# A change to a kernel

A Trainium2 kernel in raw Bass. Each change is traced through the code before it is run; then its result is given, and at the end why.

## The kernel

This version passes the check below. Lines that stand in the diff are not repeated here, as marked.

~~~python
from contextlib import ExitStack
import concourse.bass as bass
from concourse import mybir
F32 = mybir.dt.float32
F32R = mybir.dt.float32r
I32 = mybir.dt.int32
U8 = mybir.dt.uint8
ALU = mybir.AluOpType
ACT = mybir.ActivationFunctionType
P = 128
G = 4
HEADS = 8
EPS = 1e-5
# ... lines 14 to 22 stand in the diff
    eng.wait_ge(sem, value)
def hold_for(eng, sem, value, passed):
    if isinstance(value, int):
        return wait(eng, sem, value)
    eng.wait_ge(sem, value)
    eng.sem_inc(passed, 1)
def graph_layer(nc, x, adj, ln1_g, ln1_b, ln2_g, ln2_b, Wq, bq, Wk, bk, Wv, bv, Wo, bo, W1, b1, W2, b2, out):
    B, S, H = x.shape
    FF = W1.shape[1]
    NG = B // G
    D = H // HEADS
    KC = H // P
    FC = FF // P
    R = P // D
    TOK = G * P
    SCALE = float(D) ** -0.5
    assert S == P and D == 32 and TOK == BANK_COLS and KC == 2
    with ExitStack() as ctx:
        def sb(name, shape, dt=F32):
            return ctx.enter_context(nc.sbuf_tensor(name, shape, dt))
        def sem(name):
            return ctx.enter_context(nc.semaphore(name))
        ps = ctx.enter_context(nc.psum_tensor("ps", [P, 8, BANK_COLS], F32))
        w_hi = sb("w_hi", [P, 4, KC, H], F32R)
        w_lo = sb("w_lo", [P, 4, KC, H], F32R)
        w1_hi = sb("w1_hi", [P, KC, FF], F32R)
        w1_lo = sb("w1_lo", [P, KC, FF], F32R)
        w2_hi = sb("w2_hi", [P, FC, H], F32R)
        w2_lo = sb("w2_lo", [P, FC, H], F32R)
        stage_a = sb("stage_a", [P, 4, KC, H])
        stage_b = sb("stage_b", [P, KC, FF])
        stage_c = sb("stage_c", [P, FC, H])
        g1c, b1c, g2c, b2c = (sb(n, [P, KC]) for n in ("g1c", "b1c", "g2c", "b2c"))
        bqkv = sb("bqkv", [P, 3, KC])
        bff = sb("bff", [P, FC])
        qkv_bias = sb("qkv_bias", [P, 3, KC])
        ff_bias = sb("ff_bias", [P, FC])
        v_bias_wide = sb("v_bias_wide", [P, KC, P])
        bo_row = sb("bo_row", [P, H])
        b2_row = sb("b2_row", [P, H])
        o_bias_row = sb("o_bias_row", [P, H])
        ident = sb("ident", [P, P])
        x_in = sb("x_in", [P, G, H])
        adj_in = sb("adj_in", [P, G, S], U8)
        mask = sb("mask", [P, G, S])
        x_res = sb("x_res", [P, G, H])
        x_hat = sb("x_hat", [P, G, H])
        xT_hi = sb("xT_hi", [P, KC, TOK], F32R)
        xT_lo = sb("xT_lo", [P, KC, TOK], F32R)
# ... lines 72 to 84 stand in the diff
        x2 = sb("x2", [P, G, H])
        x2_res = sb("x2_res", [P, G, H])
        x2_hat = sb("x2_hat", [P, G, H])
        x2T_hi = sb("x2T_hi", [P, KC, TOK], F32R)
        x2T_lo = sb("x2T_lo", [P, KC, TOK], F32R)
        h_f32 = sb("h_f32", [P, 2, TOK])
        h_hi = sb("h_hi", [P, FC, TOK], F32R)
        h_lo = sb("h_lo", [P, FC, TOK], F32R)
        y_out = sb("y_out", [P, G, H])
        st = [sb(f"st{n}", [P, G, 6]) for n in (1, 2)]
# ... lines 95 to 103 stand in the diff
        ident_ready, bias_mm, bias_ready, wide_ready, orow_mm, orow_ready, w_ready, fold = (
            sem(n) for n in ("ident_ready", "bias_mm", "bias_ready", "wide_ready", "orow_mm", "orow_ready",
                             "w_ready", "fold"))
        pe_xT, pe_qk, pe_v, pe_score, pe_pT, pe_pv, pe_wo, pe_x2T, pe_w1, pe_w2 = (
            sem(n) for n in ("pe_xT", "pe_qk", "pe_v", "pe_score", "pe_pT", "pe_pv", "pe_wo", "pe_x2T",
                             "pe_w1", "pe_w2"))
        xT_hi_ok, qk_ok, exp_ok, x2T_hi_ok, h_f32_ok, h_hi_ok, pT_a_ok, oT_hi_ok = (
            sem(n) for n in ("xT_hi_ok", "qk_ok", "exp_ok", "x2T_hi_ok", "h_f32_ok", "h_hi_ok", "pT_a_ok",
                             "oT_hi_ok"))
        xT_lo_ok, v_ok, max_ok, neg_max_ok, inv_ok, x2T_lo_ok, h_lo_ok, pT_b_ok, oT_lo_ok, x2_ok, y_ok = (
            sem(n) for n in ("xT_lo_ok", "v_ok", "max_ok", "neg_max_ok", "inv_ok", "x2T_lo_ok", "h_lo_ok",
                             "pT_b_ok", "oT_lo_ok", "x2_ok", "y_ok"))
        stats_ok = [sem(f"stats{n}_ok") for n in (1, 2)]
        mv_ok = [sem(f"mv{n}_ok") for n in (1, 2)]
        rs_step = [sem(f"rs_step{n}") for n in (1, 2)]
        prob_n_ok, x_hat_ok, x_res_ok, x2_res_ok, x2_hat_ok, mask_ok = (
            sem(n) for n in ("prob_n_ok", "x_hat_ok", "x_res_ok", "x2_res_ok", "x2_hat_ok", "mask_ok"))
        pool_passed, dve_passed = sem("pool_passed"), sem("dve_passed")
        block = ctx.enter_context(nc.Block())
        @block.sync
        def _(sp):
            def load_group(i, first_graph):
                wait(sp, x_hat_ok, i * G)
                wait(sp, x_res_ok, i * G)
                wait(sp, mask_ok, i)
                sp.dma_start(x_in[:, :, :], x[bass.ds(first_graph, G)].rearrange("g p d -> p g d")).then_inc(x_loaded, 16)
                sp.dma_start(adj_in[:, :, :], adj[bass.ds(first_graph, G)].rearrange("g p d -> p g d")).then_inc(adj_loaded, 16)
            def store_group(m, first_graph):
                for j in range(G):
                    wait(sp, y_ok, 1 + m * G + (j + 1))
                    sp.dma_start(out[bass.ds(first_graph + j, 1)].rearrange("g p d -> p (g d)"),
                                 y_out[:, j, :]).then_inc(y_stored, 16)
            sp.sem_inc(y_stored, 1)
            sp.sem_inc(y_ok, 1)
            for n, w in enumerate((Wq, Wk, Wv, Wo)):
                sp.dma_start(stage_a[:, n, :, :], w.rearrange("(c p) n -> p c n", p=P)).then_inc(wa_in, 16)
            load_group(0, 0)
            sp.dma_start(stage_b[:, :, :], W1.rearrange("(c p) n -> p c n", p=P)).then_inc(wb_in, 16)
            sp.dma_start(stage_c[:, :, :], W2.rearrange("(c p) n -> p c n", p=P)).then_inc(wc_in, 16)
            load_group(1, G)
            with sp.Fori(1, NG - 1) as i:
                ahead = sp.snap(i * G + G)
                behind = [sp.snap(i * G - G + j) for j in range(G)]
                load_group(i + 1, ahead)
                for j in range(G):
                    sp.wait_ge(y_ok, 1 + i * G - G + (j + 1))
                    sp.dma_start(out[bass.ds(behind[j], 1)].rearrange("g p d -> p (g d)"),
                                 y_out[:, j, :]).then_inc(y_stored, 16)
            store_group(NG - 2, (NG - 2) * G)
            store_group(NG - 1, (NG - 1) * G)
            sp.wait_ge(y_stored, 1 + 16 * B)
        @block.tensor
        def _(pe):
            def split_mm(dst, pairs):
                passes = [p for sh, sl, mh, ml in pairs for p in ((sh, mh), (sh, ml), (sl, mh))]
                for n, (s, m) in enumerate(passes):
                    last = pe.matmul(dst, s, m, start=(n == 0), stop=(n == len(passes) - 1))
                return last
            def transpose_group(src, done):
                for c in range(KC):
# ... lines 164 to 170 stand in the diff
                wait(pe, xT_lo_ok, i * KC + KC)
                for n in range(2):
                    for c in range(KC):
                        cols = slice(c * P, (c + 1) * P)
# ... lines 175 to 183 stand in the diff
                              for k in range(KC)]).then_inc(pe_v, 1)
# ... lines 185 to 190 stand in the diff
                        part = slice(r * D, (r + 1) * D)
                        last = pe.matmul(ps[:, r, c * P:(c + 1) * P], qT[part, c, rows], kT[part, c, rows],
                                         start=True, stop=True)
                last.then_inc(pe_score, 1)
# ... lines 195 to 207 stand in the diff
                wait(pe, pT_b_ok, i * G + (j + 1))
                for c in range(KC):
                    for r in range(R):
                        h = c * R + r
                        last = pe.matmul(ps[r * D:(r + 1) * D, TA, c * P:(c + 1) * P], v_sb[:, j, h * D:(h + 1) * D],
                                         pT[:, h, :], start=True, stop=True)
                last.then_inc(pe_pv, 1)
            def project(i, j):
                wait(pe, oT_hi_ok, i * G + (j + 1))
                wait(pe, oT_lo_ok, i * G + (j + 1))
# ... lines 218 to 237 stand in the diff
                rows = slice(j * P, (j + 1) * P)
                passes = [p for f in range(FC) for p in ((h_hi[:, f, rows], w2_hi[:, f, :]),
                                                         (h_hi[:, f, rows], w2_lo[:, f, :]),
                                                         (h_lo[:, f, rows], w2_hi[:, f, :]))]
                first, end = {None: (0, 3 * FC), 0: (0, 3 * FC // 2), 1: (3 * FC // 2, 3 * FC)}[half]
                if first == 0:
                    wait(pe, h_hi_ok, m * FC + FC)
                    wait(pe, h_lo_ok, m * FC + FC)
                    wait(pe, y_ok, 1 + m * G + j)
                for n in range(first, end):
# ... lines 248 to 281 stand in the diff
                for c in range(KC):
                    for k in range(KC):
                        pe.matmul(ps[:, 0, n * KC + c:n * KC + c + 1], stage_a[:, n, k, c * P:(c + 1) * P],
                                  b1c[:, k:k + 1], start=(k == 0), stop=(k == KC - 1))
            pe.wait_ge(wb_in, 16)
            for f in range(FC):
                for k in range(KC):
                    last = pe.matmul(ps[:, 0, 8 + f:9 + f], stage_b[:, k, f * P:(f + 1) * P], b2c[:, k:k + 1],
                                     start=(k == 0), stop=(k == KC - 1))
            last.then_inc(bias_mm, 1)
            pe.wait_ge(wide_ready, 1)
            for k in range(KC):
                last = pe.matmul(ps[:, 1, 0:H], v_bias_wide[:, k, :], stage_a[:, 3, k, :], start=(k == 0), stop=(k == KC - 1))
# ... lines 295 to 306 stand in the diff
        def _(act):
            def copy_T(i, hi, mm_done, done):
                for c in range(KC):
                    wait(act, mm_done, i * KC + (c + 1))
                    act.copy(hi[:, c, :], ps[:, TA + c, :]).then_inc(done, 1)
            def q_k(i):
                for n, dst in enumerate((qT, kT)):
                    for c in range(KC):
                        wait(act, pe_qk, i * 4 + (n * KC + c + 1))
                        act.activation(dst[:, c, :], ps[:, n * KC + c, :], ACT.Identity, bias=qkv_bias[:, n, c:c + 1],
                                       scale=(SCALE, 1.0)[n]).then_inc(qk_ok, 1)
            def exps(i, j):
# ... lines 319 to 326 stand in the diff
                act.copy(pT[:, 0:R, :], ps[:, TA, :].rearrange("p (h q) -> p h q", h=R)).then_inc(pT_a_ok, 1)
            def attn_hi(i, j):
# ... lines 329 to 346 stand in the diff
                for j in range(G):
                    probs_T(i, j)
                    if j + 1 < G:
                        exps(i, j + 1)
                    attn_hi(i, j)
            for t, src in ((g1c[:, :], ln1_g), (b1c[:, :], ln1_b), (g2c[:, :], ln2_g), (b2c[:, :], ln2_b), (bqkv[:, 0, :], bq),
                           (bqkv[:, 1, :], bk), (bqkv[:, 2, :], bv), (bff[:, :], b1)):
                act.dma_start(t, src.rearrange("(c p) -> p c", p=P), allow_slow_non_contiguous=True).then_inc(vec_in, 16)
            act.dma_start(bo_row[:, :], bo.partition_broadcast(P)).then_inc(vec_in, 16)
            act.dma_start(b2_row[:, :], b2.partition_broadcast(P)).then_inc(vec_in, 16)
            act.wait_ge(bias_ready, 3)
# ... lines 358 to 363 stand in the diff
            def stats(ln, i, j, src):
# ... lines 365 to 390 stand in the diff
                    dve.tensor_tensor(lo[:, c, :], ps[:, TA + c, :], hi[:, c, :], ALU.subtract).then_inc(done, 1)
            def values(i):
                for j, bank in enumerate((WA, WB, TA, TB)):
                    wait(dve, pe_v, i * G + (j + 1))
                    dve.tensor_copy(v_sb[:, j, :], ps[:, bank, 0:H]).then_inc(v_ok, 1)
            def maxima(i, j):
                if j == 0:
                    wait(dve, mask_ok, i + 1)
                hold_for(dve, pe_score, i * G + (j + 1), dve_passed)
# ... lines 400 to 414 stand in the diff
            def attn_lo(i, j):
                wait(dve, oT_hi_ok, i * G + (j + 1))
                dve.tensor_tensor(oT_lo[:, :, :], ps[:, TA, 0:KC * P].rearrange("p (c q) -> p c q", c=KC),
                                  oT_hi[:, :, :], ALU.subtract).then_inc(oT_lo_ok, 1)
            def residual(i, j):
                wait(dve, pe_wo, i * G + (j + 1))
                if j == 0:
                    wait(dve, x_res_ok, i * G + G)
                    wait(dve, x2_hat_ok, i * G)
                    wait(dve, x2_res_ok, i * G)
# ... lines 425 to 435 stand in the diff
                wait(dve, y_stored, 1 + m * G * 16)
                dve.tensor_tensor(y_out[:, j, :], ps[:, WB, 0:H], x2_res[:, j, :], ALU.add).then_inc(y_ok, 1)
            def ln1_stats(i, j):
                if j == 0:
# ... lines 440 to 474 stand in the diff
                for k in range(KC):
                    dve.tensor_scalar(w_hi[:, n, k, :], stage_a[:, n, k, :], g1c[:, k:k + 1], None, ALU.mult).then_inc(fold, 1)
            dve.tensor_copy(w_hi[:, 3, :, :], stage_a[:, 3, :, :]).then_inc(fold, 1)
            dve.wait_ge(fold, 7)
            for n in range(3):
                for k in range(KC):
                    dve.scalar_tensor_tensor(out=w_lo[:, n, k, :], in0=stage_a[:, n, k, :], scalar=g1c[:, k:k + 1],
                                             in1=w_hi[:, n, k, :], op0=ALU.mult, op1=ALU.subtract).then_inc(w_ready, 1)
            dve.tensor_tensor(w_lo[:, 3, :, :], stage_a[:, 3, :, :], w_hi[:, 3, :, :], ALU.subtract).then_inc(w_ready, 1)
            dve.wait_ge(bias_mm, 1)
            dve.tensor_tensor(qkv_bias[:, :, :], ps[:, 0, 0:3 * KC].rearrange("p (n c) -> p n c", n=3), bqkv[:, :, :],
                              ALU.add).then_inc(bias_ready, 1)
            dve.tensor_tensor(ff_bias[:, :], ps[:, 0, 8:8 + FC], bff[:, :], ALU.add).then_inc(bias_ready, 1)
            dve.wait_ge(bias_ready, 2)
            dve.tensor_scalar(qkv_bias[:, 0, :], qkv_bias[:, 0, :], SCALE, None, ALU.mult).then_inc(bias_ready, 1)
            dve.tensor_copy(v_bias_wide[:, :, :], qkv_bias[:, 2, :].unsqueeze(2).broadcast_to([P, KC, P])).then_inc(wide_ready, 1)
            dve.wait_ge(orow_mm, 1)
            dve.tensor_tensor(o_bias_row[:, :], ps[:, 1, 0:H], bo_row[:, :], ALU.add).then_inc(orow_ready, 1)
            dve.wait_ge(wb_in, 16)
            for k in range(KC):
                dve.tensor_scalar(w1_hi[:, k, :], stage_b[:, k, :], g2c[:, k:k + 1], None, ALU.mult).then_inc(fold, 1)
            dve.wait_ge(wc_in, 16)
            for k in range(2):
                half = slice(k * FC // 2, (k + 1) * FC // 2)
                dve.tensor_copy(w2_hi[:, half, :], stage_c[:, half, :]).then_inc(fold, 1)
            dve.wait_ge(fold, 11)
            for k in range(KC):
                dve.scalar_tensor_tensor(out=w1_lo[:, k, :], in0=stage_b[:, k, :], scalar=g2c[:, k:k + 1],
                                         in1=w1_hi[:, k, :], op0=ALU.mult, op1=ALU.subtract).then_inc(w_ready, 1)
# ... lines 504 to 514 stand in the diff
        @block.gpsimd
        def _(pool):
            def hold(sem, value):
                hold_for(pool, sem, value, pool_passed)
            def make_mask(i):
                hold(adj_loaded, (i + 1) * 16)
                hold(max_ok, i * G * KC)
                nc.gpsimd.tensor_scalar(mask[:, :, :], adj_in[:, :, :], MASKED, -MASKED, ALU.mult, ALU.add).then_inc(mask_ok, 1)
            def apply_ln(ln, i, dst, src, done):
                hold(rs_step[ln], (i + 1) * RS_STEPS)
                for j in range(G):
                    nc.gpsimd.tensor_scalar(dst[:, j, :], src[:, j, :], neg_mu[ln][:, j:j + 1], rstd[ln][:, j:j + 1],
                                            ALU.add, ALU.mult).then_inc(done, 1)
            def ln1(i):
                hold(pe_xT, i * KC)
                apply_ln(0, i, x_hat, x_in, x_hat_ok)
            def add_o_bias(i, j):
# ... lines 532 to 557 stand in the diff
                hold(pe_x2T, i * KC)
                apply_ln(1, i, x2_hat, x2, x2_hat_ok)
            nc.gpsimd.memset(ident[:, :], 0.0).then_inc(ident_ready, 1)
            pool.wait_ge(ident_ready, 1)
            nc.gpsimd.affine_select(out=ident[:, :], in_=ident[:, :], compare_op=ALU.not_equal, fill=1.0, base=0,
                                    pattern=[[-1, P]], channel_multiplier=1).then_inc(ident_ready, 1)
            ln1(0)
            make_mask(0)
            pool.wait_ge(orow_ready, 1)
            for j in range(G):
                add_o_bias(0, j)
            body(0, True)
            with pool.Fori(1, NG - 1) as i:
                body(i, True)
            body(NG - 1, False)
_INS = ["x", "adj"] + ["L0_gnn_" + n for n in ("ln1_g", "ln1_b", "ln2_g", "ln2_b", "Wq", "bq", "Wk", "bk", "Wv", "bv",
                                               "Wo", "bo", "W1", "b1", "W2", "b2")]
def kernel(**inputs):
    import numpy as _np
    import concourse.bacc as _bacc
    from concourse import mybir as _mybir
    from concourse.bass_utils import run_bass_kernel_spmd as _run
    nc = _bacc.Bacc("TRN2", target_bir_lowering=False, num_devices=1)
    arrays, args = {}, []
    for name in _INS:
        a = _np.ascontiguousarray(inputs[name])
        arrays[f"in_{name}"] = a
        args.append(nc.dram_tensor(f"in_{name}", a.shape, _mybir.dt.from_np(a.dtype), kind="ExternalInput").ap())
    out = nc.dram_tensor("out_0", arrays["in_x"].shape, _mybir.dt.float32, kind="ExternalOutput").ap()
    graph_layer(nc, *args, out)
    r = _run(nc, [arrays], core_ids=[0])
    return r.results[0]["out_0"]
~~~

## The check

Each version is built for the chip and then run in the instruction-level simulator with its race detector on. The run must end, and the outputs must be finite and agree with the reference within bounds. A version can fail by a data race, a semaphore race, a deadlock, NaN or inf, wrong values, a read of memory that it has not written, or a refusal by the build. The simulator fills memory that was never written with NaN and refuses most reads of bytes that still belong to an earlier tile.

## Change 1, to the kernel above

~~~diff
--- before.py
+++ after.py
@@ -14,9 +14,11 @@
 MASKED = 1e30
 RSQRT_GUESS = 1597463007.0
 NEWTON = 3
+RS_PARTS = 1 + NEWTON
 RS_STEPS = 5 + 3 * NEWTON
 BANK_COLS = 512
 TA, TB, WA, WB = 4, 5, 6, 7
+UP_BANKS = (WA, WB, TA, TB)
 def wait(eng, sem, value):
     if isinstance(value, int) and value <= 0:
         return
@@ -72,13 +74,13 @@
         qT = sb("qT", [P, KC, TOK])
         kT = sb("kT", [P, KC, TOK])
         v_sb = sb("v_sb", [P, G, H])
-        masked = sb("masked", [P, HEADS, S])
-        row_max = sb("row_max", [P, HEADS])
-        neg_max = sb("neg_max", [P, HEADS])
-        prob = sb("prob", [P, HEADS, S])
-        row_sum = sb("row_sum", [P, HEADS])
-        inv_sum = sb("inv_sum", [P, HEADS])
-        prob_n = sb("prob_n", [P, HEADS, S])
+        masked = sb("masked", [P, 2, HEADS, S])
+        row_max = sb("row_max", [P, 2, HEADS])
+        neg_max = sb("neg_max", [P, 2, HEADS])
+        prob = sb("prob", [P, 2, HEADS, S])
+        row_sum = sb("row_sum", [P, 2, HEADS])
+        inv_sum = sb("inv_sum", [P, 2, HEADS])
+        prob_n = sb("prob_n", [P, 2, HEADS, S])
         pT = sb("pT", [P, HEADS, S])
         oT_hi = sb("oT_hi", [P, KC, P], F32R)
         oT_lo = sb("oT_lo", [P, KC, P], F32R)
@@ -95,9 +97,7 @@
         mv = [sb(f"mv{n}", [P, G, 2]) for n in (1, 2)]
         neg_mu = [sb(f"neg_mu{n}", [P, G]) for n in (1, 2)]
         rstd = [sb(f"rstd{n}", [P, G]) for n in (1, 2)]
-        var_eps = sb("var_eps", [P, G])
-        neg_half = sb("neg_half", [P, G])
-        nt = sb("nt", [P, G])
+        rs_tmp = [[sb(f"rs_{t}{n}", [P, G]) for t in ("var_eps", "neg_half", "a")] for n in (1, 2)]
         half_bits = sb("half_bits", [P, G], I32)
         wa_in, wb_in, wc_in, vec_in = (sem(n) for n in ("wa_in", "wb_in", "wc_in", "vec_in"))
         x_loaded, adj_loaded, y_stored = (sem(n) for n in ("x_loaded", "adj_loaded", "y_stored"))
@@ -164,7 +164,7 @@
                     for j in range(G):
                         last = pe.transpose(ps[:, TA + c, j * P:(j + 1) * P], src[:, j, c * P:(c + 1) * P], ident[:, :])
                     last.then_inc(done, 1)
-            def qkv(i):
+            def q_k(i):
                 wait(pe, x_hat_ok, i * G + G)
                 transpose_group(x_hat, pe_xT)
                 wait(pe, xT_hi_ok, i * KC + KC)
@@ -175,9 +175,13 @@
                         split_mm(ps[:, n * KC + c, :],
                                  [(w_hi[:, n, k, cols], w_lo[:, n, k, cols], xT_hi[:, k, :], xT_lo[:, k, :])
                                   for k in range(KC)]).then_inc(pe_qk, 1)
+            def values(i):
                 wait(pe, x2_ok, i * G)
                 wait(pe, y_ok, 1 + i * G - G)
                 for j, bank in enumerate((WA, WB, TA, TB)):
+                    if j == 2 and not isinstance(i, int):
+                        wait(pe, x2T_hi_ok, i * KC)
+                        wait(pe, x2T_lo_ok, i * KC)
                     rows = slice(j * P, (j + 1) * P)
                     split_mm(ps[:, bank, 0:H],
                              [(xT_hi[:, k, rows], xT_lo[:, k, rows], w_hi[:, 2, k, :], w_lo[:, 2, k, :])
@@ -185,6 +189,8 @@
             def scores(i, j):
                 if j == 0:
                     wait(pe, qk_ok, i * 4 + 4)
+                else:
+                    wait(pe, max_ok, i * G * KC + j * KC)
                 rows = slice(j * P, (j + 1) * P)
                 for c in range(KC):
                     for r in range(R):
@@ -195,13 +201,15 @@
             def transpose_probs(i, j):
                 if j == 0:
                     wait(pe, v_ok, i * G + G)
+                    if not isinstance(i, int):
+                        wait(pe, h_hi_ok, i * FC)
                 else:
                     wait(pe, oT_hi_ok, i * G + j)
                     wait(pe, oT_lo_ok, i * G + j)
                 for c in range(KC):
                     wait(pe, prob_n_ok, i * G * KC + (j * KC + c + 1))
                     for r in range(R):
-                        last = pe.transpose(ps[:, TA + c, r * P:(r + 1) * P], prob_n[:, c * R + r, :], ident[:, :])
+                        last = pe.transpose(ps[:, TA + c, r * P:(r + 1) * P], prob_n[:, j % 2, c * R + r, :], ident[:, :])
                     last.then_inc(pe_pT, 1)
             def attend(i, j):
                 wait(pe, pT_a_ok, i * G + (j + 1))
@@ -218,20 +226,18 @@
                 wait(pe, x2_ok, i * G + j)
                 split_mm(ps[:, WA, 0:H], [(oT_hi[:, k, :], oT_lo[:, k, :], w_hi[:, 3, k, :], w_lo[:, 3, k, :])
                                           for k in range(KC)]).then_inc(pe_wo, 1)
-            def mlp_up(m):
+            def mlp_transpose(m):
                 wait(pe, x2_hat_ok, m * G + G)
-                wait(pe, v_ok, m * G + 2 * G if not last_mlp[0] else NG * G)
                 transpose_group(x2_hat, pe_x2T)
+            def mlp_up(m, v_read):
                 wait(pe, x2T_hi_ok, m * KC + KC)
                 wait(pe, x2T_lo_ok, m * KC + KC)
-                if last_mlp[0]:
-                    wait(pe, x2_ok, NG * G)
-                    wait(pe, y_ok, 1 + (NG - 1) * G)
+                wait(pe, v_ok, v_read)
                 for f in range(FC):
                     cols = slice(f * P, (f + 1) * P)
-                    if f >= 2:
-                        wait(pe, h_hi_ok, m * FC + (f - 1))
-                    split_mm(ps[:, WA + f % 2, :],
+                    if f >= 4:
+                        wait(pe, h_hi_ok, m * FC + (f - 3))
+                    split_mm(ps[:, UP_BANKS[f % 4], :],
                              [(w1_hi[:, k, cols], w1_lo[:, k, cols], x2T_hi[:, k, :], x2T_lo[:, k, :])
                               for k in range(KC)]).then_inc(pe_w1, 1)
             def mlp_down(m, j, half=None):
@@ -248,34 +254,28 @@
                     last = pe.matmul(ps[:, WB, 0:H], *passes[n], start=(n == 0), stop=(n == 3 * FC - 1))
                 if end == 3 * FC:
                     last.then_inc(pe_w2, 1)
-            last_mlp = [False]
             def body(i, with_mlp):
                 m = i - 1
-                down = (lambda j, half=None: mlp_down(m, j, half)) if with_mlp else (lambda j, half=None: None)
-                qkv(i)
+                q_k(i)
+                if with_mlp:
+                    mlp_transpose(m)
+                values(i)
                 scores(i, 0)
                 if with_mlp:
-                    mlp_up(m)
-                transpose_probs(i, 0)
+                    mlp_up(m, i * G + G)
                 scores(i, 1)
-                attend(i, 0)
-                down(0)
-                transpose_probs(i, 1)
-                scores(i, 2)
-                project(i, 0)
-                attend(i, 1)
-                down(1)
-                transpose_probs(i, 2)
-                scores(i, 3)
-                project(i, 1)
-                attend(i, 2)
-                down(2)
-                transpose_probs(i, 3)
-                project(i, 2)
-                down(3, 0)
-                attend(i, 3)
-                down(3, 1)
-                project(i, 3)
+                for j in range(G):
+                    transpose_probs(i, j)
+                    if j >= 1:
+                        project(i, j - 1)
+                    if with_mlp:
+                        mlp_down(m, j, 0 if j == G - 1 else None)
+                    attend(i, j)
+                    if with_mlp and j == G - 1:
+                        mlp_down(m, j, 1)
+                    if j + 2 < G:
+                        scores(i, j + 2)
+                project(i, G - 1)
             pe.wait_ge(wa_in, 64)
             pe.wait_ge(vec_in, 16 * 10)
             for n in range(3):
@@ -295,12 +295,15 @@
             last.then_inc(orow_mm, 1)
             pe.wait_ge(ident_ready, 2)
             pe.wait_ge(orow_ready, 1)
-            pe.wait_ge(w_ready, 12)
+            pe.wait_ge(w_ready, 7)
             body(0, False)
+            pe.wait_ge(w_ready, 11)
             with pe.Fori(1, NG) as i:
                 body(i, True)
-            last_mlp[0] = True
-            mlp_up(NG - 1)
+            pe.wait_ge(x2_ok, NG * G)
+            pe.wait_ge(y_ok, 1 + (NG - 1) * G)
+            mlp_transpose(NG - 1)
+            mlp_up(NG - 1, NG * G)
             for j in range(G):
                 mlp_down(NG - 1, j)
         @block.scalar
@@ -319,8 +322,8 @@
                 for c in range(KC):
                     wait(act, neg_max_ok, i * G * KC + (j * KC + c + 1))
                     for h in range(c * R, (c + 1) * R):
-                        last = act.activation(prob[:, h, :], masked[:, h, :], ACT.Exp, bias=neg_max[:, h:h + 1],
-                                              accum_out=row_sum[:, h:h + 1])
+                        last = act.activation(prob[:, j % 2, h, :], masked[:, j % 2, h, :], ACT.Exp,
+                                              bias=neg_max[:, j % 2, h:h + 1], accum_out=row_sum[:, j % 2, h:h + 1])
                     last.then_inc(exp_ok, 1)
             def probs_T(i, j):
                 wait(act, pe_pT, i * G * KC + (j * KC + 1))
@@ -329,18 +332,19 @@
                 wait(act, pe_pv, i * G + (j + 1))
                 act.copy(oT_hi[:, :, :], ps[:, TA, 0:KC * P].rearrange("p (c q) -> p c q", c=KC)).then_inc(oT_hi_ok, 1)
             def gelus(m):
-                copy_T(m, x2T_hi, pe_x2T, x2T_hi_ok)
                 for f in range(FC):
                     wait(act, pe_w1, m * FC + (f + 1))
                     if f >= 2:
                         wait(act, h_lo_ok, m * FC + (f - 1))
-                    act.activation(h_f32[:, f % 2, :], ps[:, WA + f % 2, :], ACT.Gelu,
+                    act.activation(h_f32[:, f % 2, :], ps[:, UP_BANKS[f % 4], :], ACT.Gelu,
                                    bias=ff_bias[:, f:f + 1]).then_inc(h_f32_ok, 1)
-                    act.activation(h_hi[:, f, :], ps[:, WA + f % 2, :], ACT.Gelu,
+                    act.activation(h_hi[:, f, :], ps[:, UP_BANKS[f % 4], :], ACT.Gelu,
                                    bias=ff_bias[:, f:f + 1]).then_inc(h_hi_ok, 1)
             def body(i, with_mlp):
                 copy_T(i, xT_hi, pe_xT, xT_hi_ok)
                 q_k(i)
+                if with_mlp:
+                    copy_T(i - 1, x2T_hi, pe_x2T, x2T_hi_ok)
                 exps(i, 0)
                 if with_mlp:
                     gelus(i - 1)
@@ -358,6 +362,7 @@
             body(0, False)
             with act.Fori(1, NG) as i:
                 body(i, True)
+            copy_T(NG - 1, x2T_hi, pe_x2T, x2T_hi_ok)
             gelus(NG - 1)
         @block.vector
         def _(dve):
@@ -365,26 +370,26 @@
                 dve.bn_stats(st[ln][:, j, :], src[:, j, :]).then_inc(stats_ok[ln], 1)
                 hold_for(dve, stats_ok[ln], i * G + (j + 1), dve_passed)
                 dve.bn_aggr(mv[ln][:, j, :], st[ln][:, j, :]).then_inc(mv_ok[ln], 1)
-            def rsqrt_var(ln, i):
-                wait(dve, mv_ok[ln], i * G + G)
-                step = [0]
+            def rsqrt_var(ln, i, part):
+                step = [0 if part == 0 else 5 + 3 * (part - 1)]
                 def link(ins):
                     step[0] += 1
                     ins.then_inc(rs_step[ln], 1)
                     wait(dve, rs_step[ln], i * RS_STEPS + step[0])
-                y = rstd[ln]
-                dve.tensor_scalar(neg_mu[ln][:, :], mv[ln][:, :, 0], -1.0, None, ALU.mult).then_inc(rs_step[ln], 1)
-                step[0] += 1
-                link(dve.tensor_scalar(var_eps[:, :], mv[ln][:, :, 1], EPS, None, ALU.add))
-                link(dve.tensor_scalar(half_bits[:, :], var_eps[:, :].bitcast(I32), 1, None, ALU.logical_shift_right))
-                link(dve.tensor_scalar(y[:, :].bitcast(I32), half_bits[:, :], -1.0, RSQRT_GUESS, ALU.mult, ALU.add))
-                link(dve.tensor_scalar(neg_half[:, :], var_eps[:, :], -0.5, None, ALU.mult))
-                for _ in range(NEWTON):
-                    link(dve.tensor_tensor(nt[:, :], y[:, :], y[:, :], ALU.mult))
-                    link(dve.tensor_tensor(var_eps[:, :], nt[:, :], neg_half[:, :], ALU.mult))
-                    link(dve.scalar_tensor_tensor(out=y[:, :], in0=var_eps[:, :], scalar=1.5, in1=y[:, :],
+                y, (ve, nh, a) = rstd[ln], rs_tmp[ln]
+                if part == 0:
+                    wait(dve, mv_ok[ln], i * G + G)
+                    dve.tensor_scalar(neg_mu[ln][:, :], mv[ln][:, :, 0], -1.0, None, ALU.mult).then_inc(rs_step[ln], 1)
+                    step[0] += 1
+                    link(dve.tensor_scalar(ve[:, :], mv[ln][:, :, 1], EPS, None, ALU.add))
+                    link(dve.tensor_scalar(half_bits[:, :], ve[:, :].bitcast(I32), 1, None, ALU.logical_shift_right))
+                    link(dve.tensor_scalar(y[:, :].bitcast(I32), half_bits[:, :], -1.0, RSQRT_GUESS, ALU.mult, ALU.add))
+                    link(dve.tensor_scalar(nh[:, :], ve[:, :], -0.5, None, ALU.mult))
+                else:
+                    link(dve.tensor_tensor(a[:, :], y[:, :], y[:, :], ALU.mult))
+                    link(dve.tensor_tensor(a[:, :], a[:, :], nh[:, :], ALU.mult))
+                    link(dve.scalar_tensor_tensor(out=y[:, :], in0=a[:, :], scalar=1.5, in1=y[:, :],
                                                   op0=ALU.add, op1=ALU.mult))
-                assert step[0] == RS_STEPS
             def lo_T(i, lo, hi, hi_ok, done):
                 for c in range(KC):
                     wait(dve, hi_ok, i * KC + (c + 1))
@@ -400,15 +405,16 @@
                 for c in range(KC):
                     for r in range(R):
                         h = c * R + r
-                        last = dve.tensor_tensor_reduce(masked[:, h, :], ps[:, r, c * P:(c + 1) * P], mask[:, j, :],
-                                                        1.0, -3.0e38, ALU.add, ALU.max, row_max[:, h:h + 1])
+                        last = dve.tensor_tensor_reduce(masked[:, j % 2, h, :], ps[:, r, c * P:(c + 1) * P], mask[:, j, :],
+                                                        1.0, -3.0e38, ALU.add, ALU.max, row_max[:, j % 2, h:h + 1])
                     last.then_inc(max_ok, 1)
                     wait(dve, max_ok, i * G * KC + (j * KC + c + 1))
-                    dve.tensor_scalar(neg_max[:, c * R:(c + 1) * R], row_max[:, c * R:(c + 1) * R], -1.0, None,
+                    dve.tensor_scalar(neg_max[:, j % 2, c * R:(c + 1) * R], row_max[:, j % 2, c * R:(c + 1) * R], -1.0, None,
                                       ALU.mult).then_inc(neg_max_ok, 1)
-            def inverse(i, j):
-                wait(dve, exp_ok, i * G * KC + (j * KC + KC))
-                dve.reciprocal(inv_sum[:, :], row_sum[:, :]).then_inc(inv_ok, 1)
+            def inverse(i, j, c):
+                wait(dve, exp_ok, i * G * KC + (j * KC + c + 1))
+                hs = slice(c * R, (c + 1) * R)
+                dve.reciprocal(inv_sum[:, j % 2, hs], row_sum[:, j % 2, hs]).then_inc(inv_ok, 1)
             def probs_T(i, j):
                 wait(dve, pe_pT, i * G * KC + (j * KC + KC))
                 dve.tensor_copy(pT[:, R:2 * R, :], ps[:, TB, :].rearrange("p (h q) -> p h q", h=R)).then_inc(pT_b_ok, 1)
@@ -425,11 +431,11 @@
                 dve.tensor_tensor(x2[:, j, :], ps[:, WA, 0:H], x_res[:, j, :], ALU.add).then_inc(x2_ok, 1)
                 wait(dve, x2_ok, i * G + (j + 1))
                 stats(1, i, j, x2)
-            def gelu_lo(m):
-                lo_T(m, x2T_lo, x2T_hi, x2T_hi_ok, x2T_lo_ok)
+            def gelu_lo(m, meanwhile=lambda f: None):
                 for f in range(FC):
                     wait(dve, h_hi_ok, m * FC + (f + 1))
                     dve.tensor_tensor(h_lo[:, f, :], h_f32[:, f % 2, :], h_hi[:, f, :], ALU.subtract).then_inc(h_lo_ok, 1)
+                    meanwhile(f)
             def finish(m, j):
                 wait(dve, pe_w2, m * G + (j + 1))
                 wait(dve, x2_res_ok, m * G + (j + 1))
@@ -440,35 +446,49 @@
                     wait(dve, x_loaded, (i + 1) * 16)
                     wait(dve, x_hat_ok, i * G)
                 stats(0, i, j, x_in)
+            def next_ln1(i, f):
+                if f < G:
+                    ln1_stats(i + 1, f)
+                else:
+                    rsqrt_var(0, i + 1, f - G)
             def body(i, with_mlp, with_next):
                 m = i - 1
                 lo_T(i, xT_lo, xT_hi, xT_hi_ok, xT_lo_ok)
+                if with_mlp:
+                    for part in range(RS_PARTS):
+                        rsqrt_var(1, m, part)
+                    lo_T(m, x2T_lo, x2T_hi, x2T_hi_ok, x2T_lo_ok)
                 values(i)
                 maxima(i, 0)
-                inverse(i, 0)
+                for c in range(KC):
+                    inverse(i, 0, c)
+                meanwhile = (lambda f: next_ln1(i, f)) if with_next else (lambda f: None)
                 if with_mlp:
-                    gelu_lo(m)
+                    gelu_lo(m, meanwhile)
+                else:
+                    for f in range(FC):
+                        meanwhile(f)
+                maxima(i, 1)
                 for j in range(G):
                     probs_T(i, j)
-                    if j + 1 < G:
-                        maxima(i, j + 1)
-                    attn_lo(i, j)
-                    if j + 1 < G:
-                        inverse(i, j + 1)
                     if j >= 1:
                         residual(i, j - 1)
-                    if with_mlp:
+                    if j + 1 < G:
+                        inverse(i, j + 1, 0)
+                    if with_mlp and j < G - 1:
                         finish(m, j)
-                    if with_next and j < 2:
-                        ln1_stats(i + 1, 2 * j)
-                        ln1_stats(i + 1, 2 * j + 1)
-                    if with_next and j == 2:
-                        rsqrt_var(0, i + 1)
+                    if j + 1 < G:
+                        inverse(i, j + 1, 1)
+                    attn_lo(i, j)
+                    if with_mlp and j == G - 1:
+                        finish(m, j)
+                    if j + 2 < G:
+                        maxima(i, j + 2)
                 residual(i, G - 1)
-                rsqrt_var(1, i)
             for j in range(G):
                 ln1_stats(0, j)
-            rsqrt_var(0, 0)
+            for part in range(RS_PARTS):
+                rsqrt_var(0, 0, part)
             dve.wait_ge(wa_in, 64)
             dve.wait_ge(vec_in, 16 * 10)
             for n in range(3):
@@ -504,11 +524,13 @@
             for k in range(2):
                 half = slice(k * FC // 2, (k + 1) * FC // 2)
                 dve.tensor_tensor(w2_lo[:, half, :], stage_c[:, half, :], w2_hi[:, half, :], ALU.subtract).then_inc(w_ready, 1)
-            dve.engine_nop().then_inc(w_ready, 1)
             body(0, False, True)
             with dve.Fori(1, NG - 1) as i:
                 body(i, True, True)
             body(NG - 1, True, False)
+            for part in range(RS_PARTS):
+                rsqrt_var(1, NG - 1, part)
+            lo_T(NG - 1, x2T_lo, x2T_hi, x2T_hi_ok, x2T_lo_ok)
             gelu_lo(NG - 1)
             for j in range(G):
                 finish(NG - 1, j)
@@ -532,26 +554,28 @@
                 wait(pool, x2_ok, i * G + (j - G + 1))
                 nc.gpsimd.tensor_tensor(x_res[:, j, :], x_in[:, j, :], o_bias_row[:, :], ALU.add).then_inc(x_res_ok, 1)
             def normalise(i, j):
-                wait(pool, inv_ok, i * G + (j + 1))
-                for c in range(KC):
+                for c in range(KC):
+                    wait(pool, inv_ok, i * G * KC + (j * KC + c + 1))
                     hs = slice(c * R, (c + 1) * R)
-                    nc.gpsimd.tensor_tensor(prob_n[:, hs, :], prob[:, hs, :],
-                                            inv_sum[:, hs].unsqueeze(2).broadcast_to([P, R, S]), ALU.mult).then_inc(prob_n_ok, 1)
+                    nc.gpsimd.tensor_tensor(prob_n[:, j % 2, hs, :], prob[:, j % 2, hs, :],
+                                            inv_sum[:, j % 2, hs].unsqueeze(2).broadcast_to([P, R, S]), ALU.mult).then_inc(prob_n_ok, 1)
             def add_b2(i, j):
                 wait(pool, x2_ok, i * G + (j + 1))
                 wait(pool, y_ok, 1 + i * G + (j - G + 1))
                 nc.gpsimd.tensor_tensor(x2_res[:, j, :], x2[:, j, :], b2_row[:, :], ALU.add).then_inc(x2_res_ok, 1)
             def body(i, with_next):
-                for j in range(G):
-                    normalise(i, j)
-                    if j >= 2:
-                        add_b2(i, j - 2)
-                        if with_next:
-                            add_o_bias(i + 1, j - 2)
+                normalise(i, 0)
+                normalise(i, 1)
                 if with_next:
                     ln1(i + 1)
+                normalise(i, 2)
+                add_b2(i, 0)
+                if with_next:
+                    add_o_bias(i + 1, 0)
+                normalise(i, 3)
+                if with_next:
                     make_mask(i + 1)
-                for j in (G - 2, G - 1):
+                for j in range(1, G):
                     add_b2(i, j)
                     if with_next:
                         add_o_bias(i + 1, j)
~~~

### Trace

1. Hunks, in order.
- Constants: RS_PARTS = 4, UP_BANKS = (6, 7, 4, 5).
- Seven softmax buffers gain a dimension of 2. rs_tmp gives each layer norm its own temporaries; half_bits stays shared.
- PE: qkv splits into q_k and values. values waits on x2T_*_ok before bank TA. scores waits on max_ok for j ≥ 1. transpose_probs waits on h_hi_ok and reads slot j % 2. mlp_up splits and uses four banks. The body is reordered; the w_ready waits become 7 and 11; the tail is rewritten.
- ACT: exps use slots, gelus use UP_BANKS, and copy_T of x2T moves before exps(i, 0).
- DVE: rsqrt_var in four parts, inverse per half, next_ln1 inside gelu_lo, new body order, engine_nop removed.
- Pool: normalise waits per half; body reordered.

2. Space. With FC = 8 the weights and staging take 73,728 B. Through xT_lo the sum is 96,768; qT, kT and v_sb bring 109,056; the three doubled buffers 133,632; pT and oT 139,776; x2 to x2T_lo 160,256; the h buffers and y_out 201,216; rows, ident and v_bias_wide 205,824; small ones about 206,700. The Trainium skill's SBUF page leaves about 208 KiB usable. About 6,000 B remain.

3. rsqrt arithmetic. Part 0 makes steps 1 to 5; parts 1, 2 and 3 start at 5, 8 and 11 and end at 14 = RS_STEPS = 5 + 9. y becomes (−0.5·ve·y² + 1.5)·y. Each link waits for its own count, so `a`, `y` and the shared half_bits are ordered on DVE. next_ln1 runs f = 0..3 as stats and f = 4..7 as parts 0..3, which needs FC = 8. The shape itself is not printed; FF = 4H gives 1024 and FC = 8.

4. Can rstd be overwritten under Pool? For ln 0, `wait(dve, x_hat_ok, i * G)` with i + 1 stands before the stats, so ln1(i) has finished. For ln 1, rsqrt_var(1, m) runs in DVE body m + 1; residual(m, 0) already waited x2_hat_ok ≥ m·G, which covers ln2(m − 1). Both orders hold.

5. TA and TB through one trip, i = 1. q_k puts xT there and waits xT_hi_ok 4, xT_lo_ok 4. mlp_transpose(0) overwrites them. values writes WA and WB, then waits x2T_hi_ok 2 and x2T_lo_ok 2 before TA. mlp_up waits v_ok 8, meaning all four copies have been read. f = 4 needs h_hi_ok 1, the second gelu of f = 0; f = 7 needs 4. transpose_probs(1, 0) waits h_hi_ok 8, so f = 6 and 7 are read. The `not isinstance(i, int)` guards skip only body 0, where no x2T or gelu exists.

6. WA and WB. values waits x2_ok i·G and y_ok 1 + (i − 1)·G, covering residual(i − 1, 3) and finish(i − 2, 3). Project(i, 0) and mlp_down(m, 0) follow the h_hi_ok wait, so gelus 4 and 5 have left these banks. Later ones wait x2_ok i·G + j or y_ok 1 + m·G + j. The half-split of j = 3 interleaves attend in TA, another bank, so WB's accumulation bits survive.

7. Banks 0 to 3. scores(i, 1) waits max_ok 2 above base, scores(i, 2) waits 4, scores(i, 3) waits 6; each is exactly the previous maxima. scores(i, 0) follows qk_ok. q_k(i + 1) comes after prob_n_ok for j = 3, which descends from maxima(i, 3).

8. Slot reuse. Does maxima(i, 2) overwrite masked[0] under exps(i, 0)? DVE passed both inverse(i, 0, c), each behind exp_ok. maxima(i, 3) follows inverse(i, 1, ·) in j = 0. maxima(i + 1, 0) follows inverse(i, 2, ·).
exps(i, 2) rewrites prob[0] after ACT's probs_T(i, 1), hence after pe_pT of j = 1, which PE issues after waiting on prob_n_ok for j = 0 and 1. The same chain protects inv_sum[0] and prob_n[0] for j = 2, and the previous group's slots for j = 0 and 1.

9. oT and pT. Project(j − 1) moved after transpose_probs(j) but still precedes attend(j) on PE. attn_hi(j) waits pe_pv, and the Trainium skill's TensorE page has matmuls completing in program order, so oT cannot change under project. transpose_probs(j) itself waits for oT_hi_ok and oT_lo_ok before writing TA. pT is rewritten only after pe_pT(j), later than attend(j − 1).

10. Cycle hunt at the body's start. DVE: lo_T(i), rsqrt(1, m), lo_T(x2T), values. Pool ends body m with ln2(m), needing rs_step[1] = 14·(m + 1), which DVE supplies without x2_hat. PE then transposes; ACT has finished q_k(i) and copies. DVE subtracts, PE continues values. ACT exps(i, 0) needs scores(i, 0), issued before mlp_up. No ring forms.

11. Cycle hunt in the j loop.
- j = 0: PE transposes, down(0), attend(0), scores(2). DVE reads pT, does inverse(1, 0), finish(0), inverse(1, 1), attn_lo(0), maxima(2). scores(2) needs maxima(1), done before the loop. ACT's exps(1) needs only those maxima.
- j = 1: transpose needs normalise(1), supplied by inverse(1); residual(0) needs project(0), issued after that transpose; exps(2) needs maxima(2); scores(3) needs max_ok 6, already produced.
- j = 3: PE project(2), down half 0, attend, down half 1, project(3). DVE residual(2), attn_lo, finish, residual(3). These match.

12. Pool. normalise(i, 2) needs inverse(2), between residual(0) and finish(1). add_b2(i, 0) needs residual(i, 0) and finish(m, 0), both earlier than inverse(i, 3). ln1(i + 1) needs part 3 in the gelu phase and pe_xT from q_k(i). make_mask(i + 1) waits for all eight max_ok of group i; maxima(i, 3) does not depend on it. normalise counts are now i·8 + j·2 + c + 1, matching two inv_ok increments per j.

13. Loads and stores. ln1_stats(i + 1) waits for load i + 1. SP issues it after storing group i − 2, whose y_ok arrives in DVE body i − 1, and after x_res of group i, from Pool body i − 1. For i = 0, load 1 needs only the prologue. finish(m) waits for stores of m − 1, reached by SP in trip m or the tail.

14. w_ready. Six w_lo pieces plus one give 7; w1_lo adds 2, w2_lo adds 2: 11. All come from DVE in queue order. Body 0 uses only w_hi and w_lo, and orow_ready covers the old reads of banks 0 and 1. Each increment sits on the write itself, so removing the nop leaves no write uncovered.

15. Tail. PE waits x2_ok NG·G and y_ok 1 + (NG − 1)·G, then transposes. DVE does rsqrt(1, NG − 1), lo_T, gelu_lo; ACT copy_T, gelus. Counts continue without a gap.

16. Weighing. No fault was found. The riskiest new access is mlp_up writing TA and TB between values and transpose_probs; `wait(pe, v_ok, v_read)` closes its entry and `wait(pe, h_hi_ok, i * FC)` its exit. Remaining doubt lies in FC and the builder's handling of the many loop wait values. The forecast is a pass.

Verdict before the run: it passes the check (chance of passing: 83 in 100).

### Result

The version passed the check.

## Why change 1 passed

A near version failed with a data race:

~~~text
PsumBankConflict: PSUM bank conflict (core 0): DVE READ(ps) and the earlier PE WRITE(ps) both use PSUM bank 0, partitions 0-31, and nothing orders them: the earlier instruction is PE instruction #99 and engine DVE is only synchronized with PE instructions through #94.
Prior Instruction I-255 :  PE Matmult out=[dt.float32@ps_set+128:[[4096, 128], [1, 128]]] in=[dt.float32@kT_set+640:[[1024, 32], [1, 128]], dt.float32@qT_set+640:[[1024, 32], [1, 128]]] start_tensor_calc=True stop_tensor_calc=True tile_size=(32, 128) tile_position=(0, 0) 
[cut]
~~~

From that version to this one:

~~~diff
--- before.py
+++ after.py
@@ -190,4 +190,6 @@
                 if j == 0:
                     wait(pe, qk_ok, i * 4 + 4)
+                else:
+                    wait(pe, max_ok, i * G * KC + j * KC)
                 rows = slice(j * P, (j + 1) * P)
                 for c in range(KC):
~~~

The place most easily broken is PSUM banks 0 to 3, which every `scores` call overwrites while DVE `maxima` reads the previous scores. The old body issued `scores(i, 1)` after `transpose_probs(i, 0)`. That waits on `prob_n_ok`, which descends from `maxima(i, 0)` through exps, inverse and normalise. The new body issues `scores(i, 1)` ahead of it, so this chain no longer covers the last reader. The later `scores(i, j + 2)` also lose this chain, but they follow `attend(i, j)`, whose wait on `pT_b_ok` covers `maxima(i, j + 1)`, because DVE runs `probs_T(i, j)` after it. Only j = 1 is left open without the new wait.

`wait(pe, max_ok, i * G * KC + j * KC)` restores the order. With G = 4 and KC = 2 it waits for 2, 4 and 6 above the base for j = 1, 2, 3, exactly the increments of `maxima(i, j - 1)`.

The near version differs only by this wait. Its message names a PE write `ps_set+128` from `kT_set+640` and `qT_set+640`: 640 = 512 + 128, so c = 1, j = 1, r = 0, bank 0. DVE was synchronized through PE #94, while the write was #99. The DVE reader is likely `maxima(i, 0)`; the message names no DVE source line. The rule comes from the message and from the Trainium skill's PSUM page: two engines on one bank and quadrant must be ordered, even at different columns.

On a chip. No chip run of this version is shown, and a pass in the simulator leaves that open.

The trace in hindsight. The forecast was right. Step 7 decided it: waits of 2, 4 and 6 match the previous maxima.

Step 11 is false in "DVE reads pT": `dve.tensor_copy(pT[:, R:2 * R, :], ps[:, TB, :]...)` reads bank TB and writes pT.

Step 12 is false in "inverse(2), between residual(0) and finish(1)": only half 0 is there; `inverse(i, 2, 1)` follows `finish(m, 1)`.

Step 9 is false in "Project(j − 1) moved after transpose_probs(j)": the old body already issued `project(i, 0)` after `transpose_probs(i, 1)`, and likewise for the later j.

None of these changes the ordering conclusions. FC = 8 in steps 2 and 3 was a guess at an unprinted shape. The pass settles, for the simulator, the doubts over FC and the loop wait values.

To carry over. When a PE write to a reused PSUM bank is issued earlier than the transpose whose waits covered the last reader, check that it waits for that reader, directly or through another chain, and count the wait value for each j.
